# A change to a kernel

A Trainium2 kernel in raw Bass. Each change is traced through the code before it is run; then its result is given, and at the end why.

## The inputs

From the reference program:

~~~python
kernel_name = 'mk_cond_resid_d2_seqx_r4_60f772'
~~~

The reference program's inputs, by name, type and shape:

~~~text
x: float32 [4, 512, 512]
cond_2048: float32 [4, 512]
L0_cond_W_emb: float32 [512, 1024]
L0_cond_b_emb: float32 [1024]
L0_cond_g_norm: float32 [512]
L0_cond_W_qkv: float32 [512, 1536]
L0_cond_g_q: float32 [32]
L0_cond_g_k: float32 [32]
L0_cond_W_out: float32 [512, 512]
L1_cond_W_ih: float32 [512, 1536]
L1_cond_W_hh: float32 [512, 1536]
L1_cond_b_ih: float32 [1536]
L1_cond_b_hh: float32 [1536]
~~~

## The kernel

This version passes the check below. Parts that the changes do not touch are left out, as marked.

~~~python
from contextlib import ExitStack
import concourse.bass as bass
from concourse import mybir
ALU = mybir.AluOpType
ACT = mybir.ActivationFunctionType
F32 = mybir.dt.float32
F32R = mybir.dt.float32r
AX_X = mybir.AxisListType.X
P = 128
B, T, D = 4, 512, 512
HEADS = 16
DH = D // HEADS
KT = D // P
TT = T // P
G = HEADS // 4
EPS = 1e-6
BLK = P // B
QD = 32
N_TILES = G * TT
N_QUADS = G * TT
LAG = 6
ALL_TILES = B * N_TILES
ALL_QUADS = B * N_QUADS
N_SLOTS = ALL_QUADS + LAG + 1
N_BLK = T // BLK
RING = 36
HIST = 16
ENTRY = 3 * 17
GCOL = 3 * P
LEAD = 12
WAVE = 8
FETCH_LEAD = 17
ADD = 8
def attention_gru_kernel(nc, x, cond, W_emb, b_emb, g_norm, W_qkv, g_q, g_k, W_out,
                         W_ih, W_hh, b_ih, b_hh, out):
    with ExitStack() as ctx:
        def sb(name, shape):
            return ctx.enter_context(nc.sbuf_tensor(name, shape, F32))
        def sem(name):
            return ctx.enter_context(nc.semaphore(name))
        wqkv = sb("wqkv", [P, KT, 3 * D])
        whh = wqkv
        wih = sb("wih", [P, KT, 3 * D])
        wout = sb("wout", [P, KT, D])
        ident = sb("ident", [P, P])
        g_row = sb("g_row", [P, 2, 4, DH])
        condT = sb("condT", [P, KT, B])
        bembT = sb("bembT", [P, 2 * KT])
        gnT = sb("gnT", [P, KT])
        mod_all = sb("mod_all", [P, B, 2 * KT])
        b_in = sb("b_in", [P, GCOL])
        b_hid = sb("b_hid", [P, GCOL])
        x1T = sb("x1T", [P, KT, B, T])
        wemb = x1T[:].rearrange("p k b t -> p (k b t)")[:, 0:KT * 2 * D].rearrange("p (k n) -> p k n", k=KT)
        xb = sb("xb", [P, TT, D])
# ... lines 56 to 63 left out
        qk_rs = sb("qk_rs", [P, 2, 8])
        qn = sb("qn", [P, 2, 2 * P])
        norm_qk = sb("norm_qk", [P, 2, 2 * P])
# ... lines 67 to 74 left out
        out_rows = xb_flat[:, 0:D]
# ... lines 76 to 78 left out
        rT = sb("rT", [P, P])
        znT = sb("znT", [P, 2, P])
        r_pair = sb("r_pair", [P, 16, 2])
        v_pair = sb("v_pair", [P, 16, 2])
        z_trip = sb("z_trip", [P, 16, 3])
        with ExitStack() as attention_only:
            qkT = attention_only.enter_context(nc.sbuf_tensor("qkT", [P, 2, 2, T], F32))
            probs = attention_only.enter_context(nc.sbuf_tensor("probs", [P, 4, T], F32))
            probsT = attention_only.enter_context(nc.sbuf_tensor("probsT", [P, 4, TT, P], F32))
            v_sb = attention_only.enter_context(nc.sbuf_tensor("v_sb", [P, G, TT, P], F32))
            xnT = attention_only.enter_context(nc.sbuf_tensor("xnT", [P, 2, KT, T], F32))
            sq = attention_only.enter_context(nc.sbuf_tensor("sq", [P, 2, 2 * P], F32))
# ... lines 91 to 93 left out
        gi_spill = nc.dram_tensor("gi_spill", (2, B, P, GCOL), F32, kind="Internal").ap()
        ps = ctx.enter_context(nc.psum_tensor("ps", [P, 8, 512], F32))
        SC, PO, PJ, PM = (0, 1, 2, 3), 4, (5, 6), 7
        pj = lambda n: SC[n] if n < 4 else PJ[n % 2]
        X_SLOT, Y_SLOT, XN_SLOT = 2, 7, 11
        def piece_of(slot):
            b, u = divmod(slot, N_TILES)
            if not 0 <= slot < ALL_TILES:
                return None
            if b >= 1 and X_SLOT <= u < X_SLOT + KT:
                return "x", b, u - X_SLOT
            if b >= 1 and Y_SLOT <= u < Y_SLOT + KT:
                return "y", b - 1, u - Y_SLOT
            if b < B - 1 and XN_SLOT <= u < XN_SLOT + KT:
                return "xn", b + 1, u - XN_SLOT
            return None
        X_BANKS = (PO, PJ[0], PJ[1], PM)
        GI_BANKS, ROW_BANK = (6, 7), 7
        (ld_cond, ld_emb, ld_wqkv, ld_wout, ld_wih, ld_whh, ld_bias, ld_gi0, ld_gi1, ld_gi2, ld_gi3, ld_x, ld_g, st_gi, st_out) = (
            sem(n) for n in ("ld_cond", "ld_emb", "ld_wqkv", "ld_wout", "ld_wih", "ld_whh", "ld_bias", "ld_gi0", "ld_gi1", "ld_gi2", "ld_gi3",
                             "ld_x", "ld_g", "st_gi", "st_out"))
        s = {n: sem(n) for n in (
            "ident_zero", "ident_ready", "emb_done", "bemb1", "gn_ready", "pm_zero", "embT_done", "mod_ready", "gk_ready",
            "ssq_done", "rstd_done", "xr_ready", "xn_ps", "xnT_dve", "xnT_act", "x_ps",
            "xT_ready", "out_sent", "pool_waited",
            "proj_done", "sq_done", "ss_done", "recip_done", "half_ready", "norm_done", "ms_done", "qkms_done", "qkrs_done", "qn_done", "tqk_done", "qkT_ready",
# ... lines 120 to 123 left out
            "za_done", "zb_done", "na_done", "nb_done", "out_added", "rows_ps", "rows_ready")}
        def step_banks(step):
            first = 3 * (step % 2)
            return first, first + 1, first + 2
        def seed_parts(block_no, wave):
            first = (block_no * BLK + wave * WAVE) % RING
            count = min(WAVE, RING - first)
            done = wave * WAVE
            return [part for part in ((first, done, count), (0, done + count, WAVE - count)) if part[2] > 0]
        ld_gi = (ld_gi0, ld_gi1, ld_gi2, ld_gi3)
        def gi_landed(block_no, wave):
            return 16 * sum(2 * 4 * len(seed_parts(n, wave)) for n in range(block_no + 1))
        def elements(step, half):
            first = step % HIST * ENTRY + 3 + 24 * half
            return hist_flat[:, first:first + 24]
        def next_elements(step, half):
            first = (step + 1) % HIST * ENTRY + 3 + 24 * half - 1
            return hist_flat[:, first:first + 24]
        block = ctx.enter_context(nc.Block())
        @block.sync
        def _(sp):
            nat = lambda w: w.rearrange("(k p) n -> p k n", p=P)
            sp.dma_start(xb[:], x[0].rearrange("(t p) f -> p t f", p=P)).then_inc(ld_x, 16)
            sp.dma_start(wemb, nat(W_emb)).then_inc(ld_emb, 16)
            sp.wait_ge(ld_emb, 16)
            sp.dma_start(wqkv[:], nat(W_qkv)).then_inc(ld_wqkv, 16)
            for b in range(B):
                sp.wait_ge(s["xT_ready"], (b * KT + KT))
                if b < B - 1:
                    sp.dma_start(xb[:], x[b + 1].rearrange("(t p) f -> p t f", p=P)).then_inc(ld_x, 16)
            def spill(n, b):
                sp.wait_ge(s["gi_evac"], B * n + b + 1)
                if n >= 2 and b == 0:
                    for wave in range(4):
                        sp.wait_ge(ld_gi[wave], gi_landed(n - 2, wave))
                sp.dma_start(gi_spill[n % 2, b], gi_image[:, b, :]).then_inc(st_gi, 16)
            def fetch(n, wave, j):
                for first, done, count in seed_parts(n, wave):
                    rows = slice(QD * j + done, QD * j + done + count)
                    sp.dma_start(seeds[QD * j:QD * j + B, first:first + count, 0:2 * P],
                                 gi_spill[n % 2, :, rows, 0:2 * P]).then_inc(ld_gi[wave], 16)
                    sp.dma_start(seeds[QD * j + B:QD * j + 2 * B, first:first + count, 2 * P:3 * P],
                                 gi_spill[n % 2, :, rows, 2 * P:3 * P]).then_inc(ld_gi[wave], 16)
            def send_rows(m, b):
                sp.wait_ge(s["rows_ready"], KT * (m + 1))
                sp.dma_start(out[b, m * BLK:m * BLK + BLK, :], out_rows[BLK * b:BLK * b + BLK, :]).then_inc(st_out, 16)
            sp.wait_ge(s["seeds_clear"], 2)
            for b in range(B):
                spill(0, b)
            sp.wait_ge(st_gi, 16 * B)
            for wave in range(4):
                for j in range(4):
                    fetch(0, wave, j)
            spill(1, 0)
            for step in range(T):
                m, u = divmod(step, BLK)
                n, due = divmod(step + FETCH_LEAD, BLK)
                if 1 <= n < N_BLK and due < 16:
                    wave, j = divmod(due, 4)
                    if due == 0:
                        sp.wait_ge(st_gi, 16 * B * (n + 1))
                    sp.wait_ge(s["seeded"], step + 2)
                    fetch(n, wave, j)
                ahead, due = divmod(step + LEAD - 7, BLK)
                if ahead + 1 < N_BLK and due % 6 == 0 and due < 6 * B and step + LEAD - 7 >= 6:
                    spill(ahead + 1, due // 6)
                if m > 0 and 24 <= u < 24 + B:
                    send_rows(m - 1, u - 24)
            for b in range(B):
                send_rows(N_BLK - 1, b)
            sp.wait_ge(st_out, 16 * B * N_BLK)
        @block.gpsimd
        def _(pool):
            def await_on_pool(semaphore, value):
                pool.wait_ge(semaphore, value)
                pool.sem_inc(s["pool_waited"], 1)
            nc.gpsimd.memset(ident[:], 0.0).then_inc(s["ident_zero"], 1)
            pool.wait_ge(s["ident_zero"], 1)
            nc.gpsimd.affine_select(out=ident[:], in_=ident[:], compare_op=ALU.not_equal, fill=1.0, base=0,
                                    pattern=[[-1, P]], channel_multiplier=1).then_inc(s["ident_ready"], 1)
            nc.gpsimd.memset(half_neg[:], -0.5).then_inc(s["half_ready"], 1)
            def rms_of_rows(batch):
                await_on_pool(s["ssq_done"], (batch + 1))
                nc.gpsimd.tensor_scalar(ms[:], ssq[:], D * EPS, None, ALU.add).then_inc(s["ms_done"], 1)
                await_on_pool(s["ms_done"], (batch + 1))
                nc.gpsimd.tensor_tensor(rstd[:], ms[:], half_neg[:, 0:TT], ALU.pow).then_inc(s["rstd_done"], 1)
            await_on_pool(s["half_ready"], 1)
            rms_of_rows(0)
            pool.dma_start(wout[:], W_out.rearrange("(k p) n -> p k n", p=P)).then_inc(ld_wout, 16)
            pool.dma_start(wih[:], W_ih.rearrange("(k p) n -> p k n", p=P)).then_inc(ld_wih, 16)
            for j in range(4):
                quarter = slice(QD * j, QD * j + QD)
                for tile, source in ((b_in, b_ih), (b_hid, b_hh)):
                    pool.dma_start(tile[quarter, :].rearrange("p (n x) -> p n x", x=QD),
                                   source.rearrange("(n j x) -> j n x", j=4, x=QD)[j].partition_broadcast(QD)
                                   ).then_inc(ld_bias, 16)
            await_on_pool(s["gk_ready"], 1)
            for slot in range(N_SLOTS + 1):
                n, done = slot - 1, slot - LAG - 2
                if 0 <= n < ALL_TILES:
                    await_on_pool(s["ss_done"], n + 1)
                    nc.gpsimd.tensor_scalar(qk_ms[:, n % 2], qk_ss[:, n % 2], DH * EPS, None, ALU.add).then_inc(s["qkms_done"], 1)
                    await_on_pool(s["qkms_done"], n + 1)
                    nc.gpsimd.tensor_tensor(qk_rs[:, n % 2], qk_ms[:, n % 2], half_neg[:], ALU.pow).then_inc(s["qkrs_done"], 1)
                    await_on_pool(s["qkrs_done"], n + 1)
                    nc.gpsimd.tensor_tensor(norm_qk[:, n % 2].rearrange("p (h d) -> p h d", d=DH),
                                            g_row[:].rearrange("p a h d -> p (a h) d"),
                                            qk_rs[:, n % 2, :].unsqueeze(2).broadcast_to([P, 8, DH]), ALU.mult).then_inc(s["norm_done"], 1)
                    if n % N_TILES == 8 and n // N_TILES < B - 1:
                        rms_of_rows(n // N_TILES + 1)
                if 0 <= done < ALL_QUADS and done % TT == TT - 1:
                    b, g = divmod(done // TT, G)
                    await_on_pool(s["oT_ready"], b * G + g + 2)
                    await_on_pool(s["xT_ready"], b * KT + KT)
                    nc.gpsimd.tensor_tensor(xT[:, b % 2, g, :], xT[:, b % 2, g, :], oT[:, g, :], ALU.add).then_inc(s["ox_ready"], 1)
                if slot == ALL_TILES + 1:
                    await_on_pool(s["proj_done"], ALL_TILES)
                    pool.dma_start(whh[:], W_hh.rearrange("(k p) n -> p k n", p=P)).then_inc(ld_whh, 16)
            nc.gpsimd.memset(seeds[:, RING // 2:RING, 0:2 * P], 0.0).then_inc(s["seeds_clear"], 1)
        @block.tensor
        def _(pe):
            def transpose(dst, src):
                return nc.tensor.transpose(dst, src, ident[:])
            pe.wait_ge(ld_cond, 16 * (KT + 2))
            pe.wait_ge(ld_emb, 16)
            pe.wait_ge(s["pm_zero"], 1)
            for k in range(KT):
                for j in range(4):
                    last = nc.tensor.matmul(ps[QD * j:QD * j + B, PM, 0:2 * P], condT[:, k, :],
                                            wemb[:, k, :].rearrange("p (c j x) -> p c j x", c=2 * KT, j=4)[:, :, j, :],
                                            start=(k == 0), stop=(k == KT - 1), tile_position=(0, QD * j))
            last.then_inc(s["emb_done"], 1)
            pe.wait_ge(s["ident_ready"], 1)
            pe.wait_ge(s["mod_ready"], 1)
            for c in range(KT):
                for t in range(TT):
                    if c == 0:
                        pe.wait_ge(s["xr_ready"], t + 1)
                    last = transpose(ps[:, SC[c], P * t:P * t + P], xr[:, t, P * c:P * c + P])
                last.then_inc(s["xn_ps"], 1)
            for c in range(KT):
                for t in range(TT):
                    last = transpose(ps[:, X_BANKS[c], P * t:P * t + P], xb[:, t, P * c:P * c + P])
                last.then_inc(s["x_ps"], 1)
            pe.wait_ge(ld_wqkv, 16)
            def await_piece(slot):
                piece = piece_of(slot)
                if piece is not None:
                    kind, b, c = piece
                    if kind == "x":
                        pe.wait_ge(s["xT_ready"], b * KT + c + 1)
                    elif kind == "y":
                        pe.wait_ge(s["x1_ready"], b * KT + c + 1)
                    elif c % 2 == 0:
                        pe.wait_ge(s["xnT_dve"], 2 * b + c // 2 + 1)
                    else:
                        pe.wait_ge(s["xnT_act"], 2 * b + c // 2 + 1)
            def transpose_qk(i):
                if i == 0:
                    pe.wait_ge(s["xT_ready"], KT)
                else:
                    pe.wait_ge(s["qkT_ready"], i)
                await_piece(i + 1)
                pe.wait_ge(s["qn_done"], i + 1)
                for a in range(2):
                    last = transpose(ps[:, PM, P * a:P * a + P], qn[:, i % 2, P * a:P * a + P])
                last.then_inc(s["tqk_done"], 1)
            def out_projection(c, bank):
                for k in range(KT):
                    last = nc.tensor.matmul(ps[:, bank, :], wout[:, k, P * c:P * c + P], oT[:, k, :],
                                            start=(k == 0), stop=(k == KT - 1))
                last.then_inc(s["y_done"], 1)
            def run_piece(slot):
                kind, b, c = piece_of(slot)
                pe.wait_ge(s["qkT_ready"], slot - 1)
                if kind == "x":
                    for t in range(TT):
                        last = transpose(ps[:, PM, P * t:P * t + P], xb[:, t, P * c:P * c + P])
                    last.then_inc(s["x_ps"], 1)
                elif kind == "xn":
                    pe.wait_ge(s["xr_ready"], b * TT + TT)
                    for t in range(TT):
                        last = transpose(ps[:, PM, P * t:P * t + P], xr[:, t, P * c:P * c + P])
                    last.then_inc(s["xn_ps"], 1)
                else:
                    pe.wait_ge(ld_wout, 16)
                    pe.wait_ge(s["oT_ready"], b * G + G + 1)
                    out_projection(c, PM)
            for slot in range(N_SLOTS):
                n, i, m = slot, slot - 2, slot - LAG
                def transpose_rexp():
                    pe.wait_ge(s["rexp_done"], m)
                    transpose(ps[:, PJ[slot % 2], 3 * P:4 * P], rexp[:]).then_inc(s["rtr_done"], 1)
                def project(k):
                    b, tile = divmod(n, N_TILES)
                    g, t = divmod(tile, TT)
                    return nc.tensor.matmul(ps[:, pj(n), 0:3 * P], xnT[:, b % 2, k, P * t:P * t + P],
                                            wqkv[:, k, :].rearrange("p (a g n) -> p a g n", a=3, g=G)[:, :, g, :],
                                            start=(k == 0), stop=(k == KT - 1))
                if 0 <= m - 1 and (i < ALL_TILES or m == ALL_QUADS):
                    transpose_rexp()
                if 0 <= m < ALL_QUADS:
# ... lines 326 to 328 left out
                    for hh in range(4):
# ... lines 330 to 336 left out
                        nc.tensor.matmul(ps[:, SC[hh], :], qkT[head, g % 2, 0, P * q:P * q + P], qkT[head, g % 2, 1, :],
                                         start=True, stop=True, tile_position=(DH * hh, 0)).then_inc(s["s_done"], 1)
                        if hh == 0 and i >= ALL_TILES:
                            transpose_rexp()
# ... lines 341 to 353 left out
                                start=(kc == 0), stop=(kc == TT - 1), tile_position=(0, QD * hh))
                    last.then_inc(s["pv_done"], 1)
                if n < ALL_TILES:
                    if n % N_TILES == 0:
                        pe.wait_ge(s["xnT_dve"], 2 * (n // N_TILES) + 2)
                        pe.wait_ge(s["xnT_act"], 2 * (n // N_TILES) + 2)
                    if n >= 6:
# ... lines 361 to 382 left out
            for c in range(KT):
                out_projection(c, SC[c])
            pe.wait_ge(ld_wih, 16)
            pe.wait_ge(ld_whh, 16)
            def gi_piece(k, gates, b, block_no, bank):
                first, width = (0, 2 * P) if gates == GATES_RZ else (2 * P, P)
                for j in range(4):
                    last = nc.tensor.matmul(ps[QD * j:QD * j + QD, bank, first:first + width],
                                            x1T[:, k, b, BLK * block_no:BLK * block_no + BLK],
                                            gate_cols(wih[:, k, :], gates, j), start=(k == 0), stop=(k == KT - 1),
                                            tile_position=(0, QD * j))
                return last
            GATES_RZ, GATE_N = slice(0, 2), 2
            PIECES = [[(k, GATES_RZ)] for k in range(KT)] + [[(0, GATE_N), (1, GATE_N)], [(2, GATE_N), (3, GATE_N)]]
            def hidden_side(bank, gates, chunks, step, half):
                for k in (2 * half, 2 * half + 1):
                    first = step % HIST * ENTRY + 3 * (1 + B * k) + 1
                    for j in range(4):
                        weights = whh[:, k, :].rearrange("p (g c j x) -> p g c j x", c=KT, j=4, x=QD)[:, gates, chunks, j, :]
                        last = nc.tensor.matmul(ps[QD * j:QD * j + B, bank, 0:P],
                                                hist_flat[:, first:first + 3 * B - 2:3], weights,
                                                start=False, stop=False, skip_group_check=True, tile_position=(0, QD * j))
                return last
            R_GATE, ZN_GATES = 0, slice(1, 3)
            ALL_CHUNKS, CHUNKS_A, CHUNKS_B = slice(0, 4), slice(0, 2), slice(2, 4)
# ... lines 408 to 420 left out
            def rows_of_block(m, c):
                for b in range(B):
                    last = nc.tensor.matmul(ps[BLK * b:BLK * b + BLK, ROW_BANK, P * c:P * c + P],
                                            x1T[:, c, b, BLK * m:BLK * m + BLK], ident[:], start=True, stop=True,
                                            tile_position=(0, BLK * b))
                return last
            for step in range(T):
# ... lines 428 to 440 left out
                if n < N_BLK and q < 6 * B and step + LEAD >= 12:
                    b, i = divmod(q, 6)
                    if i == 0:
                        pe.wait_ge(s["gi_evac"], B * n + b - 1)
                        if b == 1 and n >= 3:
                            pe.wait_ge(s["rows_ready"], KT * (n - 2))
                    for k, gates in PIECES[i]:
                        last = gi_piece(k, gates, b, n, GI_BANKS[b % 2])
                    if i == 5:
                        last.then_inc(s["gi_done"], 1)
                if m > 0 and 15 <= u < 15 + KT:
                    if u == 15:
                        pe.wait_ge(s["out_added"], BLK // ADD * m)
                        if m + 1 == N_BLK:
                            pe.wait_ge(s["rows_ready"], KT * (m - 1))
                        else:
                            pe.wait_ge(s["gi_evac"], B * (m + 2))
                    rows_of_block(m - 1, u - 15).then_inc(s["rows_ps"], 1)
            pe.wait_ge(s["out_added"], T // ADD)
            pe.wait_ge(s["rows_ready"], KT * (N_BLK - 1))
            for c in range(KT):
                rows_of_block(N_BLK - 1, c).then_inc(s["rows_ps"], 1)
        @block.scalar
        def _(act):
            for k in range(KT):
                act.dma_start(condT[:, k, :], cond[:, P * k:P * k + P].rearrange("b p -> p b"),
                             allow_slow_non_contiguous=True).then_inc(ld_cond, 16)
            act.dma_start(bembT[:], b_emb.rearrange("(k p) -> p k", p=P), allow_slow_non_contiguous=True).then_inc(ld_cond, 16)
            act.dma_start(gnT[:], g_norm.rearrange("(k p) -> p k", p=P), allow_slow_non_contiguous=True).then_inc(ld_cond, 16)
            for hh in range(4):
                act.dma_start(g_row[:, 0, hh, :], g_q.partition_broadcast(P)).then_inc(ld_g, 16)
                act.dma_start(g_row[:, 1, hh, :], g_k.partition_broadcast(P)).then_inc(ld_g, 16)
            def sum_squares(part):
                for t in part:
                    last = nc.scalar.activation(xr[:, t, :], xb[:, t, :], ACT.Square, accum_out=ssq[:, t:t + 1])
                if part[-1] == TT - 1:
                    last.then_inc(s["ssq_done"], 1)
            act.wait_ge(ld_x, 16)
            sum_squares(range(TT))
            act.wait_ge(ld_g, 128)
            nc.scalar.mul(g_row[:, 1], g_row[:, 1], DH ** 0.5).then_inc(s["gk_ready"], 1)
            def scaled_rows(b, c, bank):
                act.wait_ge(s["xn_ps"], b * KT + c + 1)
                nc.scalar.activation(xnT[:, b % 2, c, :], ps[:, bank, :], ACT.Identity,
                                     bias=mod_all[:, b, KT + c:KT + c + 1],
                                     scale=mod_all[:, b, c:c + 1]).then_inc(s["xnT_act"], 1)
            def raw_rows(b, c, bank):
                act.wait_ge(s["x_ps"], b * KT + c + 1)
                if b >= 2 and c == 0:
                    act.wait_ge(s["x1_ready"], (b - 1) * KT)
                nc.scalar.activation(xT[:, b % 2, c, :], ps[:, bank, :], ACT.Copy).then_inc(s["xT_ready"], 1)
            act.wait_ge(s["mod_ready"], 1)
            for c in (1, 3):
                scaled_rows(0, c, SC[c])
            for c in range(KT):
                raw_rows(0, c, X_BANKS[c])
            for slot in range(N_SLOTS):
                j, i, m = slot - 1, slot - 2, slot - LAG
                if 0 <= j < ALL_TILES:
# ... lines 500 to 514 left out
                def evacuate_qk(i):
                    g, t = divmod(i, TT)
                    act.wait_ge(s["tqk_done"], i + 1)
                    nc.scalar.activation(qkT[:, g % 2, :, P * t:P * t + P],
                                         ps[:, PM, 0:2 * P].rearrange("p (a t) -> p a t", a=2),
                                         ACT.Copy).then_inc(s["qkT_ready"], 1)
# ... lines 521 to 540 left out
                if b < B - 1 and u in (7, 8):
                    act.wait_ge(ld_x, 16 * (b + 2))
                    sum_squares((0, 1) if u == 7 else (2, 3))
            def seed(step):
                r_bank, zna_bank, znb_bank = step_banks(step)
                nc.scalar.activation(ps[:, r_bank, 0:P], seeds[:, step % RING, 0:P], ACT.Copy)
                nc.scalar.activation(ps[:, zna_bank:znb_bank + 1, 0:P].rearrange("p h (g n) -> p h g n", g=2),
                                     seeds[:, step % RING, P:3 * P].rearrange("p (g h n) -> p h g n", g=2, h=2),
                                     ACT.Copy).then_inc(s["seeded"], 1)
            def copy_rows(c):
                nc.scalar.activation(out_rows[:, P * c:P * c + P], ps[:, ROW_BANK, P * c:P * c + P],
                                     ACT.Copy).then_inc(s["rows_ready"], 1)
            act.wait_ge(s["banks_open"], 1)
            act.wait_ge(s["pairs_ready"], 1)
# ... lines 555 to 557 left out
            for step in range(T):
# ... lines 559 to 562 left out
                for half, names in ((0, ("znaT_ready", "za_done", "va_done", "na_done")),
# ... lines 564 to 567 left out
                                         ACT.Sigmoid).then_inc(s[z_name], 1)
                    act.wait_ge(s[v_name], step + 1)
                    nc.scalar.activation(elements(step, half).rearrange("p (e s) -> p e s", s=3)[:, :, 0:3:2],
                                         v_pair[:, 8 * half:8 * half + 8, 1].unsqueeze(2).broadcast_to([P, 8, 2]),
                                         ACT.Tanh).then_inc(s[n_name], 1)
                if step + 2 < T:
                    if (step + 2) % WAVE == 0:
                        wave = (step + 2) // WAVE % 4
                        act.wait_ge(ld_gi[wave], gi_landed((step + 2) // BLK, wave))
                    seed(step + 2)
                if m > 0 and 20 <= u < 20 + KT:
                    c = u - 20
                    if c == 0:
                        act.wait_ge(st_out, 16 * B * (m - 1))
                    act.wait_ge(s["rows_ps"], KT * (m - 1) + KT)
                    copy_rows(c)
            act.wait_ge(st_out, 16 * B * (N_BLK - 1))
            for c in range(KT):
                act.wait_ge(s["rows_ps"], KT * N_BLK)
                copy_rows(c)
        @block.vector
        def _(dve):
            dve.sem_inc(s["oT_ready"], 1)
            def over_rms(batch, part):
                dve.wait_ge(s["rstd_done"], (batch + 1))
                for t in part:
                    nc.vector.tensor_scalar(xr[:, t, :], xb[:, t, :], rstd[:, t:t + 1], None, ALU.mult).then_inc(s["xr_ready"], 1)
            nc.vector.memset(ps[:, PM, :], 0.0).then_inc(s["pm_zero"], 1)
            dve.wait_ge(s["ident_ready"], 1)
            dve.wait_ge(ld_cond, 16 * (KT + 2))
            nc.vector.tensor_scalar_add(bembT[:, 0:KT], bembT[:, 0:KT], 1.0).then_inc(s["bemb1"], 1)
            nc.vector.tensor_scalar_mul(gnT[:], gnT[:], D ** 0.5).then_inc(s["gn_ready"], 1)
            over_rms(0, range(TT))
            dve.wait_ge(s["emb_done"], 1)
            nc.vector.transpose(embT, ps[:, PM, 0:2 * P]).then_inc(s["embT_done"], 1)
            dve.wait_ge(s["embT_done"], 1)
            dve.wait_ge(s["bemb1"], 1)
            dve.wait_ge(s["gn_ready"], 1)
            for c in range(KT):
                nc.vector.tensor_scalar(mod_all[:, :, c], embT[:, QD * c:QD * c + B], bembT[:, c:c + 1], gnT[:, c:c + 1],
                                        ALU.add, ALU.mult)
                last = nc.vector.tensor_scalar(mod_all[:, :, KT + c], embT[:, QD * (KT + c):QD * (KT + c) + B],
                                               bembT[:, KT + c:KT + c + 1], None, ALU.add)
            last.then_inc(s["mod_ready"], 1)
            dve.wait_ge(s["mod_ready"], 1)
            def scaled_rows(b, c, bank):
                dve.wait_ge(s["xn_ps"], b * KT + c + 1)
                nc.vector.tensor_scalar(xnT[:, b % 2, c, :], ps[:, bank, :], mod_all[:, b, c:c + 1],
                                        mod_all[:, b, KT + c:KT + c + 1], ALU.mult, ALU.add).then_inc(s["xnT_dve"], 1)
            def residual(b, c, bank):
                dve.wait_ge(s["ox_ready"], b * KT + c + 1)
                dve.wait_ge(s["y_done"], b * KT + c + 1)
                nc.vector.tensor_tensor(x1T[:, c, b, :], ps[:, bank, :], xT[:, b % 2, c, :], ALU.add).then_inc(s["x1_ready"], 1)
            for c in (0, 2):
                scaled_rows(0, c, SC[c])
            def over_qk_rms(j):
                dve.wait_ge(s["norm_done"], j + 1)
                if j >= 2:
                    dve.wait_ge(s["tqk_done"], j - 1)
                nc.vector.tensor_tensor(qn[:, j % 2, :], ps[:, pj(j), 0:2 * P], norm_qk[:, j % 2, :], ALU.mult).then_inc(s["qn_done"], 1)
            for slot in range(N_SLOTS):
                j, m = slot - 1, slot - LAG
# ... lines 630 to 642 left out
                if 0 <= m < ALL_QUADS:
                    for hh in range(4):
                        dve.wait_ge(s["s_done"], 4 * m + hh + 1)
                        nc.vector.reduce_max(negmax[:, m % 2, hh:hh + 1], ps[:, SC[hh], :], AX_X,
                                             negate=True).then_inc(s["max_done"], 1)
                    for hh in (0, 1):
                        dve.wait_ge(s["pt_done"], 4 * m + hh + 1)
                        nc.vector.tensor_copy(probsT[:, hh, :, :].rearrange("p k q -> p (k q)"),
                                              ps[:, SC[hh], :]).then_inc(s["ptev_dve"], 1)
                    dve.wait_ge(s["exp_done"], 4 * m + 4)
                    nc.vector.reciprocal(recip[:], sums[:, m % 2, :]).then_inc(s["recip_done"], 1)
                if LAG <= slot and j < ALL_TILES:
                    over_qk_rms(j)
                if 0 <= m < ALL_QUADS:
# ... lines 657 to 659 left out
                    nc.vector.tensor_copy(rexp[:].rearrange("p (h d) -> p h d", d=DH),
                                          recip[:].unsqueeze(2).broadcast_to([P, 4, DH])).then_inc(s["rexp_done"], 1)
                if 0 <= m - 1 < ALL_QUADS and (m - 1) % TT == TT - 1:
                    b, g = divmod((m - 1) // TT, G)
                    dve.wait_ge(s["pv_done"], m)
                    dve.wait_ge(s["r_ready"], m)
                    if b > 0:
                        dve.wait_ge(s["ox_ready"], b * KT)
                        dve.wait_ge(s["y_done"], b * KT)
                    nc.vector.tensor_tensor(oT[:, g, :], ps[:, PO, :], rT_sb[:, g % 2, :], ALU.mult).then_inc(s["oT_ready"], 1)
                b, u = divmod(slot, N_TILES)
                if b < B - 1 and u in (9, 10):
                    over_rms(b + 1, (0, 1) if u == 9 else (2, 3))
            nc.vector.memset(seeds[:, 0:RING // 2, 0:2 * P], 0.0)
            dve.wait_ge(ld_bias, 16 * 8)
            nc.vector.tensor_copy(seeds[:, :, 2 * P:3 * P],
                                  b_hid[:, 2 * P:3 * P].unsqueeze(1).broadcast_to([P, RING, P])
                                  ).then_inc(s["seeds_clear"], 1)
            for c in range(KT):
                residual(B - 1, c, SC[c])
            dve.wait_ge(ld_bias, 16 * 8)
            nc.vector.tensor_tensor(b_in[:, 0:2 * P], b_in[:, 0:2 * P], b_hid[:, 0:2 * P], ALU.add).then_inc(s["bias_ready"], 1)
            nc.vector.memset(r_pair[:], 0.0)
            nc.vector.memset(z_trip[:, :, 0], 0.0)
# ... lines 684 to 690 left out
            def evacuate_gi(n, b):
                dve.wait_ge(s["gi_done"], B * n + b + 1)
                if n > 0 and b == 0:
                    dve.wait_ge(st_gi, 16 * B * n)
                nc.vector.tensor_tensor(gi_image[:, b, :], ps[:, GI_BANKS[b % 2], 0:GCOL], b_in[:],
                                        ALU.add).then_inc(s["gi_evac"], 1)
            def add_out(first):
                at = first % HIST
                entries = (at + 1) % HIST
                x1_part = x1T[:].rearrange("p c b t -> p (c b) t")[:, :, first:first + ADD]
                if entries + ADD <= HIST:
                    pieces = ((0, ADD, entries),)
                else:
                    pieces = ((0, HIST - entries, entries), (HIST - entries, ADD, 0))
                for lo, hi, entry in pieces:
                    h_part = hist[:, entry:entry + hi - lo, 1:17, 1].rearrange("p t e -> p e t")
                    last = nc.vector.tensor_tensor(x1_part[:, :, lo:hi], x1_part[:, :, lo:hi], h_part, ALU.add)
                last.then_inc(s["out_added"], 1)
# ... lines 709 to 711 left out
            for step in range(T):
                m, u = divmod(step, BLK)
                r_bank, zna_bank, znb_bank = step_banks(step)
                def transpose_zn(half, bank):
                    return nc.vector.transpose(
                        znT[:, half, :].rearrange("p (r k b s) -> p k r s b", r=4, k=4, b=B, s=2), ps[:, bank, 0:P])
                def candidate(half):
                    first = 16 * half
                    return nc.vector.tensor_tensor_scan(
                        v_pair[:].rearrange("p e s -> p (e s)")[:, first:first + 16],
                        r_pair[:].rearrange("p e s -> p (e s)")[:, first:first + 16],
                        znT[:, half, 16:32], 0.0, ALU.mult, ALU.add)
                def new_state(half):
                    return nc.vector.tensor_tensor_scan(
                        next_elements(step, half), z_trip[:].rearrange("p e s -> p (e s)")[:, 24 * half:24 * half + 24],
                        elements(step, half), 0.0, ALU.mult, ALU.add)
# ... lines 728 to 754 left out
_INS = ["x", "cond_2048", "L0_cond_W_emb", "L0_cond_b_emb", "L0_cond_g_norm", "L0_cond_W_qkv", "L0_cond_g_q",
        "L0_cond_g_k", "L0_cond_W_out", "L1_cond_W_ih", "L1_cond_W_hh", "L1_cond_b_ih", "L1_cond_b_hh"]
def kernel(**inputs):
# ... lines 758 to 763 left out
    for name in _INS:
        a = _np.ascontiguousarray(inputs[name])
        arrays[f"in_{name}"] = a
        args.append(nc.dram_tensor(f"in_{name}", a.shape, _mybir.dt.from_np(a.dtype), kind="ExternalInput").ap())
    args.append(nc.dram_tensor("out_0", (B, T, D), F32, kind="ExternalOutput").ap())
# ... lines 769 to 772 left out
~~~

## The check

Each version is built for the chip and then run in the instruction-level simulator with its race detector on. The run must end, and the outputs must be finite and agree with the reference within bounds. A version can fail by a data race, a semaphore race, a deadlock, NaN or inf, wrong values, a read of memory that it has not written, or a refusal by the build. The simulator fills memory that was never written with NaN and refuses most reads of bytes that still belong to an earlier tile. The race detector takes semaphore waits and drains, with what follows from them, as order. Queue order serves between TensorE's matmuls and transposes, except in the row-tile case below; on another engine it does not order a compute instruction's write after an earlier compute instruction's read, whatever the distance. It also counts as data races, when nothing orders them, two engines on one PSUM bank and 32-partition quadrant, reads included; two matmuls from different row tiles of one tiling mode into one bank and quadrant; and two Pool instructions in which different Q7 cores both read or both write the same 16 partitions, the cores being counted from each operand's start partition. A wait on an engine's compute instruction covers its earlier compute instructions. Most reads of SBUF or PSUM bytes last written under another tensor's name are refused, padding included.

## Change 1, to the kernel above

~~~diff
--- before.py
+++ after.py
@@ -43,7 +43,8 @@
         wih = sb("wih", [P, KT, 3 * D])
         wout = sb("wout", [P, KT, D])
         ident = sb("ident", [P, P])
-        g_row = sb("g_row", [P, 2, 4, DH])
+        g_row = sb("g_row", [P, 2, DH])
+        vectors = sb("vectors", [P, P])
         condT = sb("condT", [P, KT, B])
         bembT = sb("bembT", [P, 2 * KT])
         gnT = sb("gnT", [P, KT])
@@ -79,7 +80,6 @@
         rT = sb("rT", [P, P])
         znT = sb("znT", [P, 2, P])
         r_pair = sb("r_pair", [P, 16, 2])
-        v_pair = sb("v_pair", [P, 16, 2])
         z_trip = sb("z_trip", [P, 16, 3])
         with ExitStack() as attention_only:
             qkT = attention_only.enter_context(nc.sbuf_tensor("qkT", [P, 2, 2, T], F32))
@@ -108,12 +108,14 @@
                 return "xn", b + 1, u - XN_SLOT
             return None
         X_BANKS = (PO, PJ[0], PJ[1], PM)
+        EMB_BANK, VECTORS_BANK = SC[3], SC[2]
+        N_COND, N_BEMB, N_GN = B * KT, 2 * KT, KT
         GI_BANKS, ROW_BANK = (6, 7), 7
-        (ld_cond, ld_emb, ld_wqkv, ld_wout, ld_wih, ld_whh, ld_bias, ld_gi0, ld_gi1, ld_gi2, ld_gi3, ld_x, ld_g, st_gi, st_out) = (
-            sem(n) for n in ("ld_cond", "ld_emb", "ld_wqkv", "ld_wout", "ld_wih", "ld_whh", "ld_bias", "ld_gi0", "ld_gi1", "ld_gi2", "ld_gi3",
+        (ld_cond, ld_emb0, ld_emb1, ld_emb2, ld_emb3, ld_wqkv_first, ld_wqkv_rest, ld_x_first, ld_wout, ld_wih, ld_whh, ld_bias, ld_gi0, ld_gi1, ld_gi2, ld_gi3, ld_x, ld_g, st_gi, st_out) = (
+            sem(n) for n in ("ld_cond", "ld_emb0", "ld_emb1", "ld_emb2", "ld_emb3", "ld_wqkv_first", "ld_wqkv_rest", "ld_x_first", "ld_wout", "ld_wih", "ld_whh", "ld_bias", "ld_gi0", "ld_gi1", "ld_gi2", "ld_gi3",
                              "ld_x", "ld_g", "st_gi", "st_out"))
         s = {n: sem(n) for n in (
-            "ident_zero", "ident_ready", "emb_done", "bemb1", "gn_ready", "pm_zero", "embT_done", "mod_ready", "gk_ready",
+            "ident_zero", "ident_ready", "vectors_ps", "cond_ready", "emb_done", "bank_zero", "embT_done", "mod_sum", "mod_ready", "gk_ready",
             "ssq_done", "rstd_done", "xr_ready", "xn_ps", "xnT_dve", "xnT_act", "x_ps",
             "xT_ready", "out_sent", "pool_waited",
             "proj_done", "sq_done", "ss_done", "recip_done", "half_ready", "norm_done", "ms_done", "qkms_done", "qkrs_done", "qn_done", "tqk_done", "qkT_ready",
@@ -125,12 +127,15 @@
         def step_banks(step):
             first = 3 * (step % 2)
             return first, first + 1, first + 2
+        def arguments(step, half):
+            return ps[:, step_banks(step)[1 + half], 2 * P:2 * P + 16]
         def seed_parts(block_no, wave):
             first = (block_no * BLK + wave * WAVE) % RING
             count = min(WAVE, RING - first)
             done = wave * WAVE
             return [part for part in ((first, done, count), (0, done + count, WAVE - count)) if part[2] > 0]
         ld_gi = (ld_gi0, ld_gi1, ld_gi2, ld_gi3)
+        ld_emb = (ld_emb0, ld_emb1, ld_emb2, ld_emb3)
         def gi_landed(block_no, wave):
             return 16 * sum(2 * 4 * len(seed_parts(n, wave)) for n in range(block_no + 1))
         def elements(step, half):
@@ -143,10 +148,24 @@
         @block.sync
         def _(sp):
             nat = lambda w: w.rearrange("(k p) n -> p k n", p=P)
-            sp.dma_start(xb[:], x[0].rearrange("(t p) f -> p t f", p=P)).then_inc(ld_x, 16)
-            sp.dma_start(wemb, nat(W_emb)).then_inc(ld_emb, 16)
-            sp.wait_ge(ld_emb, 16)
-            sp.dma_start(wqkv[:], nat(W_qkv)).then_inc(ld_wqkv, 16)
+            x_rows = x[0].rearrange("(t p) f -> p t f", p=P)
+            sp.dma_start(xb[:, 0:2, :], x_rows[:, 0:2, :]).then_inc(ld_x_first, 16)
+            sp.dma_start(xb[:, 2:4, :], x_rows[:, 2:4, :]).then_inc(ld_x, 16)
+            for k in range(KT):
+                sp.dma_start(wemb[:, k, :], W_emb[P * k:P * k + P, :]).then_inc(ld_emb[k], 16)
+            for a in range(3):
+                sp.dma_start(wqkv[:, :, D * a:D * a + P], nat(W_qkv)[:, :, D * a:D * a + P]).then_inc(ld_wqkv_first, 16)
+            for a in range(3):
+                sp.dma_start(wqkv[:, :, D * a + P:D * a + D], nat(W_qkv)[:, :, D * a + P:D * a + D]).then_inc(ld_wqkv_rest, 16)
+            sp.wait_ge(ld_wqkv_rest, 48)
+            sp.dma_start(wout[:], nat(W_out)).then_inc(ld_wout, 16)
+            sp.dma_start(wih[:], nat(W_ih)).then_inc(ld_wih, 16)
+            for j in range(4):
+                quarter = slice(QD * j, QD * j + QD)
+                for tile, source in ((b_in, b_ih), (b_hid, b_hh)):
+                    sp.dma_start(tile[quarter, :].rearrange("p (n x) -> p n x", x=QD),
+                                 source.rearrange("(n j x) -> j n x", j=4, x=QD)[j].partition_broadcast(QD)
+                                 ).then_inc(ld_bias, 16)
             for b in range(B):
                 sp.wait_ge(s["xT_ready"], (b * KT + KT))
                 if b < B - 1:
@@ -189,9 +208,9 @@
                     spill(ahead + 1, due // 6)
                 if m > 0 and 24 <= u < 24 + B:
                     send_rows(m - 1, u - 24)
-            for b in range(B):
-                send_rows(N_BLK - 1, b)
-            sp.wait_ge(st_out, 16 * B * N_BLK)
+            sp.wait_ge(s["rows_ready"], KT * N_BLK)
+            sp.dma_start(out[:, T - BLK:T, :], out_rows).then_inc(st_out, 16)
+            sp.wait_ge(st_out, 16 * B * (N_BLK - 1) + 16)
         @block.gpsimd
         def _(pool):
             def await_on_pool(semaphore, value):
@@ -209,14 +228,6 @@
                 nc.gpsimd.tensor_tensor(rstd[:], ms[:], half_neg[:, 0:TT], ALU.pow).then_inc(s["rstd_done"], 1)
             await_on_pool(s["half_ready"], 1)
             rms_of_rows(0)
-            pool.dma_start(wout[:], W_out.rearrange("(k p) n -> p k n", p=P)).then_inc(ld_wout, 16)
-            pool.dma_start(wih[:], W_ih.rearrange("(k p) n -> p k n", p=P)).then_inc(ld_wih, 16)
-            for j in range(4):
-                quarter = slice(QD * j, QD * j + QD)
-                for tile, source in ((b_in, b_ih), (b_hid, b_hh)):
-                    pool.dma_start(tile[quarter, :].rearrange("p (n x) -> p n x", x=QD),
-                                   source.rearrange("(n j x) -> j n x", j=4, x=QD)[j].partition_broadcast(QD)
-                                   ).then_inc(ld_bias, 16)
             await_on_pool(s["gk_ready"], 1)
             for slot in range(N_SLOTS + 1):
                 n, done = slot - 1, slot - LAG - 2
@@ -226,9 +237,10 @@
                     await_on_pool(s["qkms_done"], n + 1)
                     nc.gpsimd.tensor_tensor(qk_rs[:, n % 2], qk_ms[:, n % 2], half_neg[:], ALU.pow).then_inc(s["qkrs_done"], 1)
                     await_on_pool(s["qkrs_done"], n + 1)
-                    nc.gpsimd.tensor_tensor(norm_qk[:, n % 2].rearrange("p (h d) -> p h d", d=DH),
-                                            g_row[:].rearrange("p a h d -> p (a h) d"),
-                                            qk_rs[:, n % 2, :].unsqueeze(2).broadcast_to([P, 8, DH]), ALU.mult).then_inc(s["norm_done"], 1)
+                    nc.gpsimd.tensor_tensor(norm_qk[:, n % 2].rearrange("p (a h d) -> p a h d", a=2, d=DH),
+                                            g_row[:].unsqueeze(2).broadcast_to([P, 2, 4, DH]),
+                                            qk_rs[:, n % 2, :].rearrange("p (a h) -> p a h", a=2).unsqueeze(3).broadcast_to([P, 2, 4, DH]),
+                                            ALU.mult).then_inc(s["norm_done"], 1)
                     if n % N_TILES == 8 and n // N_TILES < B - 1:
                         rms_of_rows(n // N_TILES + 1)
                 if 0 <= done < ALL_QUADS and done % TT == TT - 1:
@@ -244,28 +256,34 @@
         def _(pe):
             def transpose(dst, src):
                 return nc.tensor.transpose(dst, src, ident[:])
-            pe.wait_ge(ld_cond, 16 * (KT + 2))
-            pe.wait_ge(ld_emb, 16)
-            pe.wait_ge(s["pm_zero"], 1)
+            pe.wait_ge(ld_cond, 16 * 3)
+            pe.wait_ge(s["ident_ready"], 1)
+            rows = N_COND + N_BEMB + N_GN
+            nc.tensor.transpose(ps[:, VECTORS_BANK, 0:rows], vectors[0:rows, :], ident[0:rows, 0:rows]).then_inc(s["vectors_ps"], 1)
+            pe.wait_ge(ld_x, 16)
+            pe.wait_ge(ld_x_first, 16)
+            for c in range(KT):
+                for t in range(TT):
+                    last = transpose(ps[:, X_BANKS[c], P * t:P * t + P], xb[:, t, P * c:P * c + P])
+                last.then_inc(s["x_ps"], 1)
+            pe.wait_ge(s["cond_ready"], 1)
+            pe.wait_ge(s["bank_zero"], 1)
             for k in range(KT):
+                pe.wait_ge(ld_emb[k], 16)
                 for j in range(4):
-                    last = nc.tensor.matmul(ps[QD * j:QD * j + B, PM, 0:2 * P], condT[:, k, :],
+                    last = nc.tensor.matmul(ps[QD * j:QD * j + B, EMB_BANK, 0:2 * P], condT[:, k, :],
                                             wemb[:, k, :].rearrange("p (c j x) -> p c j x", c=2 * KT, j=4)[:, :, j, :],
                                             start=(k == 0), stop=(k == KT - 1), tile_position=(0, QD * j))
             last.then_inc(s["emb_done"], 1)
-            pe.wait_ge(s["ident_ready"], 1)
-            pe.wait_ge(s["mod_ready"], 1)
             for c in range(KT):
+                if SC[c] == EMB_BANK:
+                    pe.wait_ge(s["embT_done"], 1)
                 for t in range(TT):
                     if c == 0:
                         pe.wait_ge(s["xr_ready"], t + 1)
                     last = transpose(ps[:, SC[c], P * t:P * t + P], xr[:, t, P * c:P * c + P])
                 last.then_inc(s["xn_ps"], 1)
-            for c in range(KT):
-                for t in range(TT):
-                    last = transpose(ps[:, X_BANKS[c], P * t:P * t + P], xb[:, t, P * c:P * c + P])
-                last.then_inc(s["x_ps"], 1)
-            pe.wait_ge(ld_wqkv, 16)
+            pe.wait_ge(ld_wqkv_first, 48)
             def await_piece(slot):
                 piece = piece_of(slot)
                 if piece is not None:
@@ -354,6 +372,8 @@
                                 start=(kc == 0), stop=(kc == TT - 1), tile_position=(0, QD * hh))
                     last.then_inc(s["pv_done"], 1)
                 if n < ALL_TILES:
+                    if n == TT:
+                        pe.wait_ge(ld_wqkv_rest, 48)
                     if n % N_TILES == 0:
                         pe.wait_ge(s["xnT_dve"], 2 * (n // N_TILES) + 2)
                         pe.wait_ge(s["xnT_act"], 2 * (n // N_TILES) + 2)
@@ -462,22 +482,21 @@
                 rows_of_block(N_BLK - 1, c).then_inc(s["rows_ps"], 1)
         @block.scalar
         def _(act):
-            for k in range(KT):
-                act.dma_start(condT[:, k, :], cond[:, P * k:P * k + P].rearrange("b p -> p b"),
-                             allow_slow_non_contiguous=True).then_inc(ld_cond, 16)
-            act.dma_start(bembT[:], b_emb.rearrange("(k p) -> p k", p=P), allow_slow_non_contiguous=True).then_inc(ld_cond, 16)
-            act.dma_start(gnT[:], g_norm.rearrange("(k p) -> p k", p=P), allow_slow_non_contiguous=True).then_inc(ld_cond, 16)
-            for hh in range(4):
-                act.dma_start(g_row[:, 0, hh, :], g_q.partition_broadcast(P)).then_inc(ld_g, 16)
-                act.dma_start(g_row[:, 1, hh, :], g_k.partition_broadcast(P)).then_inc(ld_g, 16)
+            act.dma_start(vectors[0:N_COND, :], cond.rearrange("b (k p) -> (b k) p", p=P)).then_inc(ld_cond, 16)
+            act.dma_start(vectors[N_COND:N_COND + N_BEMB, :], b_emb.rearrange("(c p) -> c p", p=P)).then_inc(ld_cond, 16)
+            act.dma_start(vectors[N_COND + N_BEMB:N_COND + N_BEMB + N_GN, :], g_norm.rearrange("(c p) -> c p", p=P)).then_inc(ld_cond, 16)
+            act.dma_start(g_row[:, 0, :], g_q.partition_broadcast(P)).then_inc(ld_g, 16)
+            act.dma_start(g_row[:, 1, :], g_k.partition_broadcast(P)).then_inc(ld_g, 16)
             def sum_squares(part):
                 for t in part:
                     last = nc.scalar.activation(xr[:, t, :], xb[:, t, :], ACT.Square, accum_out=ssq[:, t:t + 1])
                 if part[-1] == TT - 1:
                     last.then_inc(s["ssq_done"], 1)
+            act.wait_ge(ld_x_first, 16)
+            sum_squares((0, 1))
             act.wait_ge(ld_x, 16)
-            sum_squares(range(TT))
-            act.wait_ge(ld_g, 128)
+            sum_squares((2, 3))
+            act.wait_ge(ld_g, 32)
             nc.scalar.mul(g_row[:, 1], g_row[:, 1], DH ** 0.5).then_inc(s["gk_ready"], 1)
             def scaled_rows(b, c, bank):
                 act.wait_ge(s["xn_ps"], b * KT + c + 1)
@@ -489,11 +508,11 @@
                 if b >= 2 and c == 0:
                     act.wait_ge(s["x1_ready"], (b - 1) * KT)
                 nc.scalar.activation(xT[:, b % 2, c, :], ps[:, bank, :], ACT.Copy).then_inc(s["xT_ready"], 1)
+            for c in range(KT):
+                raw_rows(0, c, X_BANKS[c])
             act.wait_ge(s["mod_ready"], 1)
             for c in (1, 3):
                 scaled_rows(0, c, SC[c])
-            for c in range(KT):
-                raw_rows(0, c, X_BANKS[c])
             for slot in range(N_SLOTS):
                 j, i, m = slot - 1, slot - 2, slot - LAG
                 if 0 <= j < ALL_TILES:
@@ -568,7 +587,7 @@
                                          ACT.Sigmoid).then_inc(s[z_name], 1)
                     act.wait_ge(s[v_name], step + 1)
                     nc.scalar.activation(elements(step, half).rearrange("p (e s) -> p e s", s=3)[:, :, 0:3:2],
-                                         v_pair[:, 8 * half:8 * half + 8, 1].unsqueeze(2).broadcast_to([P, 8, 2]),
+                                         arguments(step, half)[:, 1:16:2].unsqueeze(2).broadcast_to([P, 8, 2]),
                                          ACT.Tanh).then_inc(s[n_name], 1)
                 if step + 2 < T:
                     if (step + 2) % WAVE == 0:
@@ -592,23 +611,23 @@
                 dve.wait_ge(s["rstd_done"], (batch + 1))
                 for t in part:
                     nc.vector.tensor_scalar(xr[:, t, :], xb[:, t, :], rstd[:, t:t + 1], None, ALU.mult).then_inc(s["xr_ready"], 1)
-            nc.vector.memset(ps[:, PM, :], 0.0).then_inc(s["pm_zero"], 1)
-            dve.wait_ge(s["ident_ready"], 1)
-            dve.wait_ge(ld_cond, 16 * (KT + 2))
-            nc.vector.tensor_scalar_add(bembT[:, 0:KT], bembT[:, 0:KT], 1.0).then_inc(s["bemb1"], 1)
-            nc.vector.tensor_scalar_mul(gnT[:], gnT[:], D ** 0.5).then_inc(s["gn_ready"], 1)
+            nc.vector.memset(ps[:, EMB_BANK, 0:2 * P], 0.0).then_inc(s["bank_zero"], 1)
+            dve.wait_ge(s["vectors_ps"], 1)
+            nc.vector.tensor_copy(condT[:], ps[:, VECTORS_BANK, 0:N_COND].rearrange("p (b k) -> p k b", k=KT))
+            nc.vector.tensor_scalar(bembT[:, 0:KT], ps[:, VECTORS_BANK, N_COND:N_COND + KT], 1.0, None, ALU.add)
+            nc.vector.tensor_copy(bembT[:, KT:2 * KT], ps[:, VECTORS_BANK, N_COND + KT:N_COND + N_BEMB])
+            nc.vector.tensor_scalar(gnT[:], ps[:, VECTORS_BANK, N_COND + N_BEMB:N_COND + N_BEMB + N_GN], D ** 0.5, None,
+                                    ALU.mult).then_inc(s["cond_ready"], 1)
             over_rms(0, range(TT))
             dve.wait_ge(s["emb_done"], 1)
-            nc.vector.transpose(embT, ps[:, PM, 0:2 * P]).then_inc(s["embT_done"], 1)
+            nc.vector.transpose(embT, ps[:, EMB_BANK, 0:2 * P]).then_inc(s["embT_done"], 1)
             dve.wait_ge(s["embT_done"], 1)
-            dve.wait_ge(s["bemb1"], 1)
-            dve.wait_ge(s["gn_ready"], 1)
-            for c in range(KT):
-                nc.vector.tensor_scalar(mod_all[:, :, c], embT[:, QD * c:QD * c + B], bembT[:, c:c + 1], gnT[:, c:c + 1],
-                                        ALU.add, ALU.mult)
-                last = nc.vector.tensor_scalar(mod_all[:, :, KT + c], embT[:, QD * (KT + c):QD * (KT + c) + B],
-                                               bembT[:, KT + c:KT + c + 1], None, ALU.add)
-            last.then_inc(s["mod_ready"], 1)
+            dve.wait_ge(s["cond_ready"], 1)
+            nc.vector.tensor_tensor(mod_all[:].rearrange("p b c -> p c b"), embT.rearrange("p (c x) -> p c x", x=QD)[:, :, 0:B],
+                                    bembT[:].unsqueeze(2).broadcast_to([P, 2 * KT, B]), ALU.add).then_inc(s["mod_sum"], 1)
+            dve.wait_ge(s["mod_sum"], 1)
+            nc.vector.tensor_tensor(mod_all[:, :, 0:KT], mod_all[:, :, 0:KT], gnT[:].unsqueeze(1).broadcast_to([P, B, KT]),
+                                    ALU.mult).then_inc(s["mod_ready"], 1)
             dve.wait_ge(s["mod_ready"], 1)
             def scaled_rows(b, c, bank):
                 dve.wait_ge(s["xn_ps"], b * KT + c + 1)
@@ -718,7 +737,7 @@
                 def candidate(half):
                     first = 16 * half
                     return nc.vector.tensor_tensor_scan(
-                        v_pair[:].rearrange("p e s -> p (e s)")[:, first:first + 16],
+                        arguments(step, half),
                         r_pair[:].rearrange("p e s -> p (e s)")[:, first:first + 16],
                         znT[:, half, 16:32], 0.0, ALU.mult, ALU.add)
                 def new_state(half):
~~~

### Trace

1. Diff, hunk by hunk.
- `g_row` becomes [P,2,DH]; `vectors` [P,P] is added; `v_pair` is removed.
- `EMB_BANK`=3, `VECTORS_BANK`=2; `N_COND`=16, `N_BEMB`=8, `N_GN`=4.
- Load semaphores: four `ld_emb`, `ld_wqkv_first`/`ld_wqkv_rest`, `ld_x_first`. Others: `vectors_ps`, `cond_ready`, `bank_zero`, `mod_sum`.
- `arguments(step, half)`: PSUM columns 256:272 of the zn banks.
- SP: x[0] in two halves, W_emb in four parts, W_qkv in six, then wout, wih and the biases (moved from Pool). The last block's output becomes one DMA.
- Pool: the `norm_qk` multiply is now 4-D with a broadcast `g_row`.
- PE: vector transpose, x transposes moved before the embedding and the xn transposes, new waits.
- ACT: contiguous vector loads, split `sum_squares`, `raw_rows(0, ...)` moved before `mod_ready`; Tanh reads PSUM.
- DVE: condT, bembT and gnT come from PSUM; `mod_all` takes two instructions; the candidate scan writes PSUM.

2. Space. `g_row` goes from 1024 to 256 bytes, `vectors` adds 512 and `v_pair` frees 128. The total shrinks by 384 bytes, so no space problem comes from this.

3. Vectors. Three ACT DMAs fill rows 0:16, 16:24 and 24:28, and PE waits `ld_cond` 48. The transpose reads `vectors[0:28, :]` and writes columns 0:28 of bank 2. DVE reads 0:16 as (b k), matching "(b k) p"; 16:20, 20:24 and 24:28 follow. All these bytes are written. Each DVE instruction takes at most one tensor input from PSUM, as the Trainium skill's PSUM page requires. `cond_ready` sits on the last of the four and covers the earlier three; DVE itself waits on it before reading bembT.

4. Banks 2 and 3. DVE memsets bank 3 columns 0:256, and PE waits `bank_zero` before the embedding matmuls. DVE reads the bank after `emb_done`, and the xn transpose with c=3 waits `embT_done`. Bank 2 is read by DVE before `over_rms`, and PE writes it for c=2 only after `xr_ready` 4. Banks 4 to 7 take the x transposes, which ACT reads in `raw_rows`. For batch 0 the `xnT_act` increments now come after `raw_rows` on ACT, and PE waits `xnT_act` 2 at n=0, so the projections at n=4 and 5 into banks 5 and 6 are ordered too.

5. Modulation. `mod_all` sum: c-major view [P,8,4] from embT plus bembT, then `mod_sum` is waited before the in-place multiply on 0:KT. The result is (emb + b + 1)·gn·sqrt(D) under the old formula: bembT's first KT columns carry the +1. Values agree.

6. Does the split x load reach every reader? ACT waits `ld_x_first` for tiles 0,1 and `ld_x` 16 for tiles 2,3. PE waits both. DVE reaches xb through `rstd_done`, from Pool's `ssq_done`, from ACT after both waits. For batch 1 ACT waits 16·2=32, and `ld_x` gives 16+16. The counts hold.

7. Who still reads xb when it is overwritten? SP runs `sp.wait_ge(s["xT_ready"], (b * KT + KT))`, with b=0 the value 4, then `sp.dma_start(xb[:], x[b + 1]...)`. The readers of x[0] are ACT `sum_squares`, PE's x transposes, and DVE `over_rms(0, range(TT))`, which reads `xb[:, t, :]`.
- ACT: `sum_squares` is earlier on the engine that increments `xT_ready`, so it is covered.
- PE: `raw_rows` waits `x_ps` 1 to 4, so the transposes are covered.
- DVE: before the change, PE's x transposes followed the xn transposes, which waited `xr_ready` 1 to 4. Hence `xT_ready` 4 implied that `over_rms` was finished.

8. Is that link still there? PE now issues the x transposes after waits on `ld_cond`, `ident_ready`, `ld_x` and `ld_x_first` only. None comes from DVE; `cond_ready` and `bank_zero` are waited after them. ACT's `raw_rows(0, c)` now stands before `mod_ready`, and its `b >= 2` wait is inactive. Its earlier waits are the x loads and `ld_g`. So `xT_ready` 4 can be reached with no DVE `over_rms` instruction executed.

9. Could SP's other waits close it? SP passes `sp.wait_ge(ld_wqkv_rest, 48)`, a wait on its own DMAs, none of which waits on DVE. wout, wih and eight bias DMAs are issued without waits. This gives elapsed time but no semaphore path. ACT's g_row multiply and Pool's `rstd_done` run before or beside `over_rms`, not after it. All lines in this stretch are printed. The DMA write of xb with x[1] and the four DVE reads of x[0] are therefore unordered: a read/write race on xb. For later batches, x pieces of batch b sit at u=2..5 of b, after `over_rms(b)` at u=9,10 of b-1 via the xn pieces' `xr_ready` wait, so only batch 0 is exposed.

10. Weights. wqkv first: three DMAs, waited at 48. Tiles n=0..3 use group g=0, columns 0:128 of each third. At n=4 PE waits `ld_wqkv_rest` 48. wemb aliases x1T, not wqkv, so dropping the `ld_emb` wait before the wqkv load opens nothing. Each k waits its own `ld_emb[k]`. Closed.

11. Pool multiply: g_row [P,2,4 broadcast,32] and qk_rs [P,2,4,32 broadcast] match head order (a h). Cores stay on their own partitions. `gk_ready` covers the K scaling, and `ld_g` 32 matches two DMAs.

12. PSUM arguments. Step 0 uses banks 1 and 2, step 1 banks 4 and 5, step 511 banks 4 and 5. The scan has SBUF inputs and an fp32 PSUM output. DVE has already read the zn bank in its transpose, and PE's next write there follows `seeded` for step+2, which ACT issues after both Tanh reads, each gated by `v_name`. ACT reads odd columns 1..15 of the 16 written. The half-1 write and half-0 read use different banks. The GI and row banks are 6 and 7. The omitted DVE loop body hides its own waits, but no printed line conflicts.

13. Final store. `rows_ready` 64 is awaited, and `st_out` ends at 16·60+16=976, which matches. The DMA pairs `out[:, T - BLK:T, :]`, [4,32,512], with `out_rows`, [128,512]. Element count and order agree; whether the builder takes unequal shapes the Trainium skill does not say. A small build risk remains.

14. Weighing. The missing order of step 8 exists on every schedule, as it lacks any semaphore path, even though the weight loads likely make the values come out right. The store shape is only a possibility. The forecast is a data race on xb between SP's load of x[1] and DVE's `over_rms(0)`.

Verdict before the run: it fails with a data race (chance of passing: 5 in 100).

### Result

The version failed with a data race.

~~~text
RaceCondition: Single-core race (core 0)
WRITE(xb) without proper synchronization with prior op READ(xb) which is DVE instruction #6, but this WRITE is only synchronized with DVE instructions through #0. The current op is SDMA packets on HWDGE queue of SP (qSPDynamicHW) engines 0,1,2,3,4,5,6,7,8,9,10,11,12,13,14,15 (#22 on engine 0).
Prior Instruction I-42308 : DVE TensorScalarPtr wait:S[rstd_done]>=1 out=[dt.float32@xr_set:[[2048, 128], [1, 512]]] in=[dt.float32@xb_set:[[2048, 128], [1, 512]], dt.float32@rstd_set:[[4, 128], [1, 1]]] op0=AluOpType.mult reverse0=False op1=AluOpType.bypass reverse1=False apply_transpose=False is_tensor_scalar_addr=False is_scalar_tensor_tensor=False is_tensor_tensor_scan=False negate_second_output=False  update:S[xr_ready]++1
Current Instruction I-76 :  SP DMACopy wait:S[xT_ready]>=4 out=[dt.float32@xb_set:[[2048, 128], [512, 4], [1, 512]]] in=[dt.float32@in_x_set+262144:[[512, 128], [65536, 4], [1, 512]]] queue=qSPDynamicHW mode=Copy oob_is_err=True cce_op=AluOpType.bypass single_packet=False ant_dge_precooked=True  update:S[ld_x]+=16
~~~

## Trying a fix

Steps 7 to 9 name this fault: DVE instruction #6, after `rstd_done` >= 1, reads `xb`; the SP write, released by `xT_ready` >= 4, is ordered only through DVE #0. A wait on `xr_ready` before each reload restores the lost order and leaves the transposes early.

~~~diff
--- before.py
+++ after.py
@@ -170,4 +170,5 @@
                 sp.wait_ge(s["xT_ready"], (b * KT + KT))
                 if b < B - 1:
+                    sp.wait_ge(s["xr_ready"], b * TT + TT)
                     sp.dma_start(xb[:], x[b + 1].rearrange("(t p) f -> p t f", p=P)).then_inc(ld_x, 16)
             def spill(n, b):
~~~

Each batch adds four to `xr_ready`, so the counts 4, 8 and 12 cover every DVE read before the reload. Those increments depend on the earlier `xb` load, never on the one being held, so no waiting cycle arises. No space is added. The left-out alias of `embT`, against the earlier `raw_rows`, and the PSUM arguments remain the main risks of a second fault; the printed waits speak against the latter. Chance of passing: 86 in 100.

The patched version passed the check.

The run confirms that the added wait removes the reported race and that the check finds no second fault in the patched version; that version was not run on a chip. It cures the fault and keeps the whole change. It gives up the overlap of the load of x[1] with `over_rms(0)`. At b=1 and b=2 it adds nothing, since PE's xn pieces already wait on `xr_ready`. The run does not test those waits singly.

## Why change 1 failed

The check's text gives the rule: semaphore waits and drains, with what follows from them, count as order; elapsed time is not among them. Before the change, PE's order between the xn and x transposes carried `xr_ready` into `xT_ready`.

The Trainium skill's page "Trainium Architecture — The Big Picture" calls unsynchronized concurrent access to one memory a real hazard. On a chip, a late DVE would scale rows of x[1] as rows of x[0]. The intervening weight loads make that unlikely but do not exclude it.

The trace in hindsight. The forecast was right. Step 8 decided it, step 7 named the old link and step 9 ruled out SP's other waits; these steps hold. The recount agrees: 1024 to 256 bytes for `g_row` and 384 bytes less in total, `rows_ready` 4·16 = 64, `st_out` 16·60+16 = 976.

In step 12, PE's write following `seeded` and DVE's prior transpose rest on left-out loop lines. The patched version passes, which settles for the build and simulator the store shape doubted in step 13 and the PSUM arguments of step 12. It does not test the claim that ends step 9, that only batch 0 is exposed, because the patch waits before all three reloads. That claim rests on the printed `piece_of` and `run_piece`, by which PE's xn pieces wait on `xr_ready` before the x pieces of the same batch; the calls of `run_piece`, and ACT's copies of the later x pieces, stand in left-out lines.

To carry over. When transposes or copies move ahead of other work on an engine, list every buffer whose reuse waits on their semaphore, directly or through another engine, and check that each other use of that buffer, here the reads of DVE's `over_rms`, is still implied by that wait or by another wait before the reuse.
